# First-block small-table ids: one compact load spread over partitions by TensorE into the prod banks, with the wanted-buffer and dense-weight staging rearranged

A Trainium2 kernel in raw Bass, reviewed for correctness before it was run.

## The reference

~~~python
import numpy as np
import jax
import jax.numpy as jnp
def _softmax(x, axis=-1):
    return jax.nn.softmax(x, axis=axis)
def _gelu(x):
    return jax.nn.gelu(x, approximate=True)
def _silu(x):
    return jax.nn.silu(x)
def _sigmoid(x):
    return jax.nn.sigmoid(x)
def _layernorm(x, axis=-1, eps=1e-05):
    m = jnp.mean(x, axis=axis, keepdims=True)
    v = jnp.var(x, axis=axis, keepdims=True)
    return (x - m) / jnp.sqrt(v + eps)
def _scatter_add(tgt, idx, src, axis=0):
    return tgt.at[idx].add(src)
def _segment_sum(src, seg, n):
    return jax.ops.segment_sum(src, seg, n)
kernel_name = 'mk_dlrm_tower_d1_rec_r8_5cd529'
def setup_inputs(seed: int=0):
    np.random.seed(seed)
    _w = jnp.asarray
    def _rec_inputs():
        import jax
        import jax.numpy as jnp
        _tk = jax.random.key(seed)
        ids = jnp.stack([jax.random.randint(jax.random.fold_in(_tk, 200 + f), (2048,), 0, v, jnp.int32) for f, v in enumerate([12500, 1250, 1250, 12500, 125000, 1250, 1250, 12500, 12500, 12500, 1000, 12500, 12500, 1000, 1250, 12500, 1250, 1000, 1250, 1000, 1250, 1000, 1250, 1000, 1000, 1250])], axis=1)
        tbl_0 = 0.05 * jax.random.normal(jax.random.fold_in(_tk, 500 + 0), (12500, 128), jnp.float32)
        tbl_1 = 0.05 * jax.random.normal(jax.random.fold_in(_tk, 500 + 1), (1250, 128), jnp.float32)
        tbl_2 = 0.05 * jax.random.normal(jax.random.fold_in(_tk, 500 + 2), (1250, 128), jnp.float32)
        tbl_3 = 0.05 * jax.random.normal(jax.random.fold_in(_tk, 500 + 3), (12500, 128), jnp.float32)
        tbl_4 = 0.05 * jax.random.normal(jax.random.fold_in(_tk, 500 + 4), (125000, 128), jnp.float32)
        tbl_5 = 0.05 * jax.random.normal(jax.random.fold_in(_tk, 500 + 5), (1250, 128), jnp.float32)
        tbl_6 = 0.05 * jax.random.normal(jax.random.fold_in(_tk, 500 + 6), (1250, 128), jnp.float32)
        tbl_7 = 0.05 * jax.random.normal(jax.random.fold_in(_tk, 500 + 7), (12500, 128), jnp.float32)
        tbl_8 = 0.05 * jax.random.normal(jax.random.fold_in(_tk, 500 + 8), (12500, 128), jnp.float32)
        tbl_9 = 0.05 * jax.random.normal(jax.random.fold_in(_tk, 500 + 9), (12500, 128), jnp.float32)
        tbl_10 = 0.05 * jax.random.normal(jax.random.fold_in(_tk, 500 + 10), (1000, 128), jnp.float32)
        tbl_11 = 0.05 * jax.random.normal(jax.random.fold_in(_tk, 500 + 11), (12500, 128), jnp.float32)
        tbl_12 = 0.05 * jax.random.normal(jax.random.fold_in(_tk, 500 + 12), (12500, 128), jnp.float32)
        tbl_13 = 0.05 * jax.random.normal(jax.random.fold_in(_tk, 500 + 13), (1000, 128), jnp.float32)
        tbl_14 = 0.05 * jax.random.normal(jax.random.fold_in(_tk, 500 + 14), (1250, 128), jnp.float32)
        tbl_15 = 0.05 * jax.random.normal(jax.random.fold_in(_tk, 500 + 15), (12500, 128), jnp.float32)
        tbl_16 = 0.05 * jax.random.normal(jax.random.fold_in(_tk, 500 + 16), (1250, 128), jnp.float32)
        tbl_17 = 0.05 * jax.random.normal(jax.random.fold_in(_tk, 500 + 17), (1000, 128), jnp.float32)
        tbl_18 = 0.05 * jax.random.normal(jax.random.fold_in(_tk, 500 + 18), (1250, 128), jnp.float32)
        tbl_19 = 0.05 * jax.random.normal(jax.random.fold_in(_tk, 500 + 19), (1000, 128), jnp.float32)
        tbl_20 = 0.05 * jax.random.normal(jax.random.fold_in(_tk, 500 + 20), (1250, 128), jnp.float32)
        tbl_21 = 0.05 * jax.random.normal(jax.random.fold_in(_tk, 500 + 21), (1000, 128), jnp.float32)
        tbl_22 = 0.05 * jax.random.normal(jax.random.fold_in(_tk, 500 + 22), (1250, 128), jnp.float32)
        tbl_23 = 0.05 * jax.random.normal(jax.random.fold_in(_tk, 500 + 23), (1000, 128), jnp.float32)
        tbl_24 = 0.05 * jax.random.normal(jax.random.fold_in(_tk, 500 + 24), (1000, 128), jnp.float32)
        tbl_25 = 0.05 * jax.random.normal(jax.random.fold_in(_tk, 500 + 25), (1250, 128), jnp.float32)
        _rk = jax.random.fold_in(_tk, 7)
        r_dense_features = -0.000520686 + 1.00062 * jax.random.normal(jax.random.fold_in(_rk, 101), (2048, 128), jnp.float32)
        W_top1 = 0.0405887 * jax.random.normal(jax.random.fold_in(_tk, 801), (607, 512), jnp.float32)
        W_top2 = 0.0441942 * jax.random.normal(jax.random.fold_in(_tk, 802), (512, 256), jnp.float32)
        W_top3 = 0.0625 * jax.random.normal(jax.random.fold_in(_tk, 803), (256, 1), jnp.float32)
        b_top1 = jnp.zeros((512,), jnp.float32)
        b_top2 = jnp.zeros((256,), jnp.float32)
        return (r_dense_features, ids, tbl_0, tbl_1, tbl_2, tbl_3, tbl_4, tbl_5, tbl_6, tbl_7, tbl_8, tbl_9, tbl_10, tbl_11, tbl_12, tbl_13, tbl_14, tbl_15, tbl_16, tbl_17, tbl_18, tbl_19, tbl_20, tbl_21, tbl_22, tbl_23, tbl_24, tbl_25, W_top1, b_top1, W_top2, b_top2, W_top3)
    r_dense_features, ids, tbl_0, tbl_1, tbl_2, tbl_3, tbl_4, tbl_5, tbl_6, tbl_7, tbl_8, tbl_9, tbl_10, tbl_11, tbl_12, tbl_13, tbl_14, tbl_15, tbl_16, tbl_17, tbl_18, tbl_19, tbl_20, tbl_21, tbl_22, tbl_23, tbl_24, tbl_25, W_top1, b_top1, W_top2, b_top2, W_top3 = _rec_inputs()
    def _L0_rec_setup():
        import jax, jax.numpy as jnp
        import numpy as np
        F = 26
        key = jax.random.key(seed)
        k1, k2 = jax.random.split(key)
        B, D = (2048, 128)
        dense_features = jax.random.normal(k1, (B, D), dtype=jnp.float32)
        sparse_features = jax.random.normal(k2, (B, F, D), dtype=jnp.float32)
        return {'dense_features': dense_features, 'sparse_features': sparse_features}
    _L0_rec_all = _L0_rec_setup()
    _L0_rec_in = {k: v for k, v in _L0_rec_all.items() if k in ()}
    del _L0_rec_all
    return {'r_dense_features': r_dense_features, 'ids': ids, 'tbl_0': tbl_0, 'tbl_1': tbl_1, 'tbl_2': tbl_2, 'tbl_3': tbl_3, 'tbl_4': tbl_4, 'tbl_5': tbl_5, 'tbl_6': tbl_6, 'tbl_7': tbl_7, 'tbl_8': tbl_8, 'tbl_9': tbl_9, 'tbl_10': tbl_10, 'tbl_11': tbl_11, 'tbl_12': tbl_12, 'tbl_13': tbl_13, 'tbl_14': tbl_14, 'tbl_15': tbl_15, 'tbl_16': tbl_16, 'tbl_17': tbl_17, 'tbl_18': tbl_18, 'tbl_19': tbl_19, 'tbl_20': tbl_20, 'tbl_21': tbl_21, 'tbl_22': tbl_22, 'tbl_23': tbl_23, 'tbl_24': tbl_24, 'tbl_25': tbl_25, 'W_top1': W_top1, 'b_top1': b_top1, 'W_top2': W_top2, 'b_top2': b_top2, 'W_top3': W_top3}
def reference(r_dense_features, ids, tbl_0, tbl_1, tbl_2, tbl_3, tbl_4, tbl_5, tbl_6, tbl_7, tbl_8, tbl_9, tbl_10, tbl_11, tbl_12, tbl_13, tbl_14, tbl_15, tbl_16, tbl_17, tbl_18, tbl_19, tbl_20, tbl_21, tbl_22, tbl_23, tbl_24, tbl_25, W_top1, b_top1, W_top2, b_top2, W_top3):
    import jax
    import jax.numpy as jnp
    def _L0_rec_ref(dense_features, sparse_features):
        import jax, jax.numpy as jnp
        import numpy as np
        F = 26
        B, D = dense_features.shape
        combined = jnp.concatenate((dense_features[:, None, :], sparse_features), axis=1)
        interactions = jnp.einsum('bfd,bgd->bfg', combined, combined)
        iu, ju = jnp.triu_indices(F + 1, k=1)
        interactions_flat = interactions[:, iu, ju]
        return jnp.concatenate((dense_features, interactions_flat), axis=1)
    e = jnp.stack([tbl_0[ids[:, 0]], tbl_1[ids[:, 1]], tbl_2[ids[:, 2]], tbl_3[ids[:, 3]], tbl_4[ids[:, 4]], tbl_5[ids[:, 5]], tbl_6[ids[:, 6]], tbl_7[ids[:, 7]], tbl_8[ids[:, 8]], tbl_9[ids[:, 9]], tbl_10[ids[:, 10]], tbl_11[ids[:, 11]], tbl_12[ids[:, 12]], tbl_13[ids[:, 13]], tbl_14[ids[:, 14]], tbl_15[ids[:, 15]], tbl_16[ids[:, 16]], tbl_17[ids[:, 17]], tbl_18[ids[:, 18]], tbl_19[ids[:, 19]], tbl_20[ids[:, 20]], tbl_21[ids[:, 21]], tbl_22[ids[:, 22]], tbl_23[ids[:, 23]], tbl_24[ids[:, 24]], tbl_25[ids[:, 25]]], axis=1)
    z = _L0_rec_ref(r_dense_features, e)
    z = z.reshape(z.shape[0], -1)
    h = jnp.concatenate([z, r_dense_features], axis=1)
    h = jnp.maximum(h @ W_top1 + b_top1, 0.0)
    h = jnp.maximum(h @ W_top2 + b_top2, 0.0)
    y = h @ W_top3
    return y
_drawn_inputs = setup_inputs
def setup_inputs(seed=0):
    import zlib
    import numpy as np
    out = dict(_drawn_inputs(seed))
    spreads = {'b_top1': (0.0, 0.1), 'b_top2': (0.0, 0.1)}
    factors = {}
    for name, (base, spread) in spreads.items():
        noise = np.random.default_rng([zlib.crc32(name.encode()), seed]).standard_normal(out[name].shape)
        drawn = base * np.exp(spread * noise) if base else spread * noise
        out[name] = jnp.asarray(drawn.astype(out[name].dtype))
    for name, factor in factors.items():
        out[name] = (out[name] * factor).astype(out[name].dtype)
    return out
~~~

## The kernel before

This version passed the check below.

~~~python
import numpy as np
import concourse.bass as bass
from concourse import mybir
from contextlib import ExitStack
F32 = mybir.dt.float32
F32R = mybir.dt.float32r
I32 = mybir.dt.int32
ALU = mybir.AluOpType
ACT = mybir.ActivationFunctionType
P = 128
D = 128
BATCH = 2048
TILES = BATCH // P
LAST = TILES - 1
JT = 2
BLOCKS = TILES // JT
BS = JT * P
N_TABLES = 26
SMALL = (10, 13, 17, 19, 21, 23, 24, 25)
SMALL_ROWS = (1000,) * 7 + (1250,)
LARGE = tuple(f for f in range(N_TABLES) if f not in SMALL)
CP = 125
CH = tuple(r // CP for r in SMALL_ROWS)
CH_AT = tuple(sum(CH[:k]) for k in range(len(CH)))
MAX_CH = max(CH)
NS, NG = len(SMALL), len(LARGE)
SLOTS = 1 + NS + NG
ORDER = (0,) + tuple(1 + f for f in SMALL) + tuple(1 + f for f in LARGE)
LOOKUPS = BLOCKS * NS
GS = 4
GROUPS = P // GS
BANK = 512
SEGS = 4
SEG_GROUPS = GROUPS // SEGS
BANK_GROUPS = 4
SEG_BANKS = SEG_GROUPS // BANK_GROUPS
W = P // GS
FT = P * W
OWN = (GS - 1) * W + SLOTS
FEAT_TILES = 4
TB = 4
CHUNK = tuple((g, min(TB, NG - g)) for g in range(0, NG, TB))
NC = len(CHUNK)
SLOTS_OF_ROWS = 6
TURNS_AT = ((0,), (1,), (2,), tuple(range(3, NC)))
PAIRS = SLOTS * (SLOTS - 1) // 2
DELTAS = PAIRS // SLOTS
XW = SLOTS + DELTAS
PC = 3
PR = PAIRS // PC
H1, H2 = 512, 256
N1, N2 = H1 // P, H2 // P
WHOLE_FIRST = (1, 3, 5, 7)
WANTED = 8
DENSE = 4
def lookup_at(t, s):
    u = SEGS * (t % 2) + s
    return (t // 2 + 1) * NS + u if u < NS and t // 2 + 1 < BLOCKS else None
def arrivals(q):
    return sum(16 * CHUNK[i % NC][1] for i in range(q % SLOTS_OF_ROWS, q + 1, SLOTS_OF_ROWS))
def tower_program(nc, gather_ids, small_ids, dense_cols, dense_rows, small_tables, large_tables,
                  w_pairs, w_dense, w_dense2, w2, w3, b1, b2, y):
    ctx = ExitStack()
    with ctx:
        def sb(name, shape, dt=F32):
            return ctx.enter_context(nc.sbuf_tensor(name, shape, dt))
        def sem(name):
            return ctx.enter_context(nc.semaphore(name))
        rows = sb("rows", [P, SLOTS_OF_ROWS, TB * D])
        feats = sb("feats", [P, FEAT_TILES * FT])
        onehot = [sb(f"onehot{i}", [CP, MAX_CH, BS], F32R) for i in range(2)]
        table_hi = sb("table_hi", [CP, sum(CH) * D], F32R)
        table_lo = sb("table_lo", [CP, sum(CH) * D], F32R)
        wanted = [sb(f"wanted{i}", [P, BS], I32) for i in range(WANTED)]
        row_no_i = sb("row_no_i", [CP, sum(sorted(set(CH)))], I32)
        row_no = sb("row_no", [CP, sum(sorted(set(CH)))])
        one = sb("one", [CP, 1])
        ids = sb("ids", [P, TILES, NG], I32)
        ident = sb("ident", [P, P])
        diag = [sb(f"diag{i}", [P, GROUPS * SLOTS]) for i in range(2)]
        table = sb("table", [P, W * XW])
        pairs = sb("pairs", [P, PAIRS])
        pairs_t = sb("pairs_t", [PR, PC * P])
        dense = [sb(f"dense{i}", [P, P]) for i in range(DENSE)]
        w1_sb = sb("w1_sb", [P, (PC + 1) * H1])
        w_add = sb("w_add", [P, H1])
        w2_sb = sb("w2_sb", [P, N1 * H2])
        w3_sb = sb("w3_sb", [P, N2])
        b1_sb = sb("b1_sb", [P, N1])
        b2_sb = sb("b2_sb", [P, N2])
        h1 = sb("h1", [P, N1 * P])
        h2 = sb("h2", [P, N2 * P])
        y_sb = sb("y_sb", [1, 2 * P])
        turn = [ctx.enter_context(nc.psum_tensor(f"turn{i}", [P, BANK], F32)) for i in range(2)]
        prod = [ctx.enter_context(nc.psum_tensor(f"prod{i}", [P, SEG_BANKS * BANK], F32)) for i in range(2)]
        look = ctx.enter_context(nc.psum_tensor("look", [P, BANK], F32))
        mlp = ctx.enter_context(nc.psum_tensor("mlp", [P, BANK], F32))
        ids_first_in = sem("ids_first_in")
        ids_rest_in = sem("ids_rest_in")
        gathered = [sem(f"gathered{i}") for i in range(SLOTS_OF_ROWS)]
        wanted_in = [sem(f"wanted_in{i}") for i in range(WANTED)]
        raw_in = [sem(f"raw_in{i}") for i in range(NS)]
        dense_in = [sem(f"dense_in{i}") for i in range(DENSE)]
        w_dense_in = sem("w_dense_in")
        w_in = sem("w_in")
        w1_ready = sem("w1_ready")
        ident_zero = sem("ident_zero")
        ident_ready = sem("ident_ready")
        row_no_made = sem("row_no_made")
        one_made = sem("one_made")
        diag_ready = sem("diag_ready")
        row_no_ready = sem("row_no_ready")
        pads_ready = sem("pads_ready")
        hi_ready = [sem(f"hi_ready{i}") for i in range(NS)]
        lo_ready = [sem(f"lo_ready{i}") for i in range(NS)]
        onehot_ready = sem("onehot_ready")
        look_full = sem("look_full")
        look_read = sem("look_read")
        turn_full = sem("turn_full")
        turn_read = sem("turn_read")
        dense_placed = sem("dense_placed")
        prod_full = sem("prod_full")
        prod_read = sem("prod_read")
        table_made = sem("table_made")
        table_wrapped = sem("table_wrapped")
        pairs_made = sem("pairs_made")
        pairs_turned = sem("pairs_turned")
        pairs_t_ready = sem("pairs_t_ready")
        l1_full = sem("l1_full")
        h1_ready = sem("h1_ready")
        l2_full = sem("l2_full")
        h2_ready = sem("h2_ready")
        l3_full = sem("l3_full")
        y_ready = sem("y_ready")
        y_stored = [sem(f"y_stored{i}") for i in range(2)]
        tail_l1_full = sem("tail_l1_full")
        tail_h1_ready = [sem(f"tail_h1_ready{i}") for i in range(2)]
        tail_l2_full = sem("tail_l2_full")
        tail_h2_ready = [sem(f"tail_h2_ready{i}") for i in range(2)]
        def slots_of(t):
            return feats[:, t % FEAT_TILES * FT:(t % FEAT_TILES + 1) * FT].rearrange("d (b w) -> d w b", w=W)
        def raw_table(k):
            if CH[k] == MAX_CH:
                return table[0:CP, 0:CH[k] * D]
            return feats[0:CP, 2 * FT + k * CH[k] * D:2 * FT + (k + 1) * CH[k] * D]
        def part_of(part, k):
            return part[:, CH_AT[k] * D:(CH_AT[k] + CH[k]) * D]
        def row_nos_at(h):
            return sum(x for x in set(CH) if x < h)
        def tail_bank(n):
            return prod[n // SEG_BANKS][:, (n % SEG_BANKS) * BANK:(n % SEG_BANKS) * BANK + P]
        def look_bank(v):
            return mlp if v < NS and v % 2 else look
        block = ctx.enter_context(nc.Block())
        @block.sync
        def _(sp):
            def load_wanted(v):
                if v >= WANTED:
                    sp.wait_ge(onehot_ready, v - WANTED + 1)
                sp.dma_start(wanted[v % WANTED][:, :],
                             small_ids[v // NS:v // NS + 1, v % NS, :].broadcast_to([P, BS]))\
                    .then_inc(wanted_in[v % WANTED], 16)
            def load_table(k):
                src = small_tables[k].rearrange("(p c) d -> p (c d)", c=CH[k])
                for a, b in ((0, 112), (112, CP)):
                    sp.dma_start(raw_table(k)[a:b, :], src[a:b, :]).then_inc(raw_in[k], 16)
            def load_dense(t):
                if t >= DENSE:
                    sp.wait_ge(l1_full, t - DENSE + 1)
                sp.dma_start(dense[t % DENSE][:, :], dense_rows[t]).then_inc(dense_in[t % DENSE], 16)
            def store_result(t):
                sp.wait_ge(y_ready, t + 1)
                sp.dma_start(y[t:t + 1, :], y_sb[:, (t % 2) * P:(t % 2 + 1) * P]).then_inc(y_stored[t % 2], 16)
            for k in range(NS):
                load_wanted(k)
                load_table(k)
                if k == 3:
                    load_dense(0)
            sp.dma_start(w1_sb[:, PC * H1:], w_dense).then_inc(w_dense_in, 16)
            sp.dma_start(w_add[:, :], w_dense2).then_inc(w_dense_in, 16)
            for v in range(NS, NS + WANTED - 1):
                load_wanted(v)
            load_dense(1)
            sp.dma_start(w1_sb[0:PR, 0:PC * H1].rearrange("p (c n) -> p c n", c=PC),
                         w_pairs.rearrange("c p n -> p c n")).then_inc(w_in, 16)
            sp.dma_start(w2_sb[:, :].rearrange("p (c n) -> p c n", c=N1),
                         w2.rearrange("(c p) n -> p c n", c=N1)).then_inc(w_in, 16)
            sp.dma_start(w3_sb[:, :], w3).then_inc(w_in, 16)
            sp.dma_start(b1_sb[:, :], b1).then_inc(w_in, 16)
            sp.dma_start(b2_sb[:, :], b2).then_inc(w_in, 16)
            for t in range(TILES):
                for s in range(SEGS):
                    v = lookup_at(t, s)
                    if v is not None and v + WANTED - 1 < LOOKUPS:
                        load_wanted(v + WANTED - 1)
                    if s == 1 and t + 2 < TILES:
                        load_dense(t + 2)
                    if s == 1 and t >= 2:
                        store_result(t - 2)
            store_result(TILES - 2)
            store_result(TILES - 1)
            for i in range(2):
                sp.wait_ge(y_stored[i], 16 * TILES // 2)
        @block.gpsimd
        def _(gp):
            for h in sorted(set(CH)):
                gp.iota(row_no_i[:, row_nos_at(h):row_nos_at(h) + h], pattern=[[1, h]], base=0, channel_multiplier=h)\
                    .then_inc(row_no_made, 1)
            gp.memset(ident[:, :], 0.0).then_inc(ident_zero, 1)
            gp.wait_ge(ident_zero, 1)
            gp.affine_select(out=ident[:, :], in_=ident[:, :], compare_op=ALU.not_equal, fill=1.0,
                             base=0, pattern=[[-1, P]], channel_multiplier=1).then_inc(ident_ready, 1)
            gp.wait_ge(ids_first_in, 16)
            for t in range(TILES):
                if t == 1:
                    gp.wait_ge(ids_rest_in, 16)
                for k, (g, m) in enumerate(CHUNK):
                    q = NC * t + k
                    if q >= SLOTS_OF_ROWS:
                        gp.wait_ge(turn_full, q - SLOTS_OF_ROWS + 1)
                    for f in range(m):
                        gp.indirect_dma_start(rows[:, q % SLOTS_OF_ROWS, f * D:(f + 1) * D], None, large_tables[g + f],
                                              bass.IndirectOffsetOnAxis(ap=ids[:, t, g + f:g + f + 1], axis=0))\
                            .then_inc(gathered[q % SLOTS_OF_ROWS], 16)
        @block.scalar
        def _(act):
            def round_table(k):
                act.wait_ge(raw_in[k], 32)
                nc.scalar.activation(part_of(table_hi, k), raw_table(k), ACT.Copy).then_inc(hi_ready[k], 1)
            def empty_lookup(v):
                act.wait_ge(look_full, v + 1)
                if v == NS:
                    act.wait_ge(pads_ready, FEAT_TILES)
                at = v // NS % 2 * JT * FT
                nc.scalar.activation(feats[:, at:at + JT * FT].rearrange("d (b w) -> d w b", w=W)[:, 1 + v % NS, :],
                                     look_bank(v)[:, 0:BS], ACT.Copy)\
                    .then_inc(look_read, 1)
            def empty_turn(t, k):
                q, (g, m) = NC * t + k, CHUNK[k]
                act.wait_ge(turn_full, q + 1)
                nc.scalar.activation(slots_of(t)[:, 1 + NS + g:1 + NS + g + m, :],
                                     turn[q % 2][:, 0:m * P].rearrange("d (f b) -> d f b", f=m), ACT.Copy)\
                    .then_inc(turn_read, 1)
            def place_dense(t):
                act.wait_ge(dense_in[t % DENSE], 16 * (t // DENSE + 1))
                nc.scalar.activation(slots_of(t)[:, 0, :].rearrange("d (n s) -> d n s", s=GS),
                                     dense[t % DENSE][:, :].rearrange("d (s n) -> d n s", s=GS), ACT.Copy)\
                    .then_inc(dense_placed, 1)
            def read_products(t, s):
                act.wait_ge(prod_full, SEGS * t + s + 1)
                if s == 0 and t >= 2:
                    act.wait_ge(table_made, t - 1)
                for i in range(GS):
                    last = nc.scalar.activation(
                        diag[t % 2][W * i:W * i + SLOTS, s * SEG_GROUPS * SLOTS:(s + 1) * SEG_GROUPS * SLOTS],
                        prod_part(prod[s % 2], i), ACT.Copy)
                last.then_inc(prod_read, 1)
            def copy_pairs(t, bank=mlp):
                act.wait_ge(pairs_turned, t + 1)
                nc.scalar.activation(pairs_t[:, :], bank[0:PR, 0:PC * P], ACT.Copy).then_inc(pairs_t_ready, 1)
            def copy_result(t):
                act.wait_ge(l3_full, t + 1)
                if t >= 2:
                    act.wait_ge(y_stored[t % 2], 16 * (t // 2))
                nc.scalar.activation(y_sb[:, (t % 2) * P:(t % 2 + 1) * P], mlp[0:1, 0:P], ACT.Copy).then_inc(y_ready, 1)
            act.dma_start(ids[:, 0, :], gather_ids[0]).then_inc(ids_first_in, 16)
            act.dma_start(ids[:, 1:, :], gather_ids[1:].rearrange("t p n -> p t n")).then_inc(ids_rest_in, 16)
            act.wait_ge(one_made, 1)
            nc.scalar.activation(y_sb[0:1, 0:1], one[0:1, :], ACT.Relu)
            round_table(0)
            round_table(2)
            empty_lookup(0)
            round_table(1)
            empty_lookup(1)
            round_table(4)
            empty_lookup(2)
            empty_turn(0, 0)
            round_table(3)
            empty_lookup(3)
            place_dense(0)
            round_table(6)
            empty_lookup(4)
            empty_turn(0, 1)
            round_table(5)
            empty_lookup(5)
            empty_turn(0, 2)
            empty_lookup(6)
            empty_turn(0, 3)
            round_table(7)
            empty_lookup(7)
            empty_turn(0, 4)
            act.wait_ge(diag_ready, 2)
            for t in range(LAST):
                for s in range(SEGS):
                    read_products(t, s)
                    if s == 0 and t >= 2:
                        copy_result(t - 2)
                    if t + 1 < TILES:
                        for k in TURNS_AT[s]:
                            empty_turn(t + 1, k)
                        if s == 1:
                            place_dense(t + 1)
                    if (v := lookup_at(t, s)) is not None:
                        empty_lookup(v)
                    if s == 1 and t >= 1:
                        copy_pairs(t - 1)
            read_products(LAST, 0)
            copy_result(LAST - 2)
            read_products(LAST, 1)
            copy_pairs(LAST - 1)
            read_products(LAST, 2)
            read_products(LAST, 3)
            act.wait_ge(l1_full, LAST)
            for n in range(N1):
                last = nc.scalar.activation(h1[:, n * P:(n + 1) * P], mlp[:, n * P:(n + 1) * P], ACT.Relu,
                                            bias=b1_sb[:, n:n + 1])
            last.then_inc(h1_ready, 1)
            copy_pairs(LAST, look)
            for n in range(0, N1, 2):
                act.wait_ge(tail_l1_full, n + 1)
                nc.scalar.activation(h1[:, n * P:(n + 1) * P], tail_bank(n), ACT.Relu, bias=b1_sb[:, n:n + 1])\
                    .then_inc(tail_h1_ready[0], 1)
            copy_result(LAST - 1)
            act.wait_ge(tail_l2_full, 1)
            nc.scalar.activation(h2[:, 0:P], turn[0][:, 0:P], ACT.Relu, bias=b2_sb[:, 0:1])\
                .then_inc(tail_h2_ready[0], 1)
            copy_result(LAST)
        @block.vector
        def _(dve):
            def one_hot(v):
                dve.wait_ge(wanted_in[v % WANTED], 16 * (v // WANTED + 1))
                if v >= 2:
                    dve.wait_ge(look_full, v - 1)
                h = CH[v % NS]
                for c in range(row_nos_at(h), row_nos_at(h) + h):
                    made = nc.vector.tensor_scalar(onehot[v % 2][:, c - row_nos_at(h), :], wanted[v % WANTED][0:CP, :],
                                                   row_no[:, c:c + 1], None, ALU.is_equal)
                made.then_inc(onehot_ready, 1)
            def second_part(k):
                dve.wait_ge(hi_ready[k], 1)
                nc.vector.tensor_tensor(part_of(table_lo, k), raw_table(k), part_of(table_hi, k).bitcast(F32),
                                        ALU.subtract).then_inc(lo_ready[k], 1)
            def make_table(t):
                dve.wait_ge(prod_read, SEGS * (t + 1))
                if t:
                    dve.wait_ge(pairs_made, t)
                by_row = table[:, :].rearrange("p (i x) -> p i x", x=XW)
                nc.vector.transpose(by_row[:, :, 0:SLOTS].rearrange("p i j -> p j i"),
                                    diag[t % 2][:, :].rearrange("p (n j) -> p j n", j=SLOTS)).then_inc(table_made, 1)
                dve.wait_ge(table_made, t + 1)
                wrapped = slice(SLOTS - DELTAS, SLOTS)
                nc.vector.tensor_copy(by_row[:, wrapped, SLOTS:XW], by_row[:, wrapped, 0:DELTAS])\
                    .then_inc(table_wrapped, 1)
                dve.wait_ge(table_wrapped, t + 1)
                if t:
                    dve.wait_ge(pairs_turned, t)
                after = bass.AP(tensor=table[:, :].tensor, offset=1, ap=[[W * XW, P], [XW + 1, SLOTS], [1, DELTAS]])
                nc.vector.tensor_copy(pairs[:, :].rearrange("p (i k) -> p i k", k=DELTAS), after)\
                    .then_inc(pairs_made, 1)
            def finish(out, bank, bias, n):
                return nc.vector.tensor_scalar(out[:, n * P:(n + 1) * P], bank, bias[:, n:n + 1], 0.0, ALU.add, ALU.max)
            def finish_first_layer(t):
                dve.wait_ge(l1_full, t + 1)
                for n in range(N1):
                    last = finish(h1, mlp[:, n * P:(n + 1) * P], b1_sb, n)
                last.then_inc(h1_ready, 1)
            def finish_second_layer(t):
                dve.wait_ge(l2_full, t + 1)
                for n in range(N2):
                    last = finish(h2, mlp[:, n * P:(n + 1) * P], b2_sb, n)
                last.then_inc(h2_ready, 1)
            for i in range(2):
                nc.vector.memset(slots_of(i)[:, SLOTS:W, :], 0.0).then_inc(pads_ready, 1)
            nc.vector.memset(one[:, :], 1.0).then_inc(one_made, 1)
            dve.wait_ge(row_no_made, len(set(CH)))
            nc.vector.tensor_copy(row_no[:, :], row_no_i[:, :]).then_inc(row_no_ready, 1)
            dve.wait_ge(row_no_ready, 1)
            for k in range(NS):
                one_hot(k)
                if k not in WHOLE_FIRST:
                    second_part(k)
            second_part(1)
            one_hot(NS)
            second_part(3)
            second_part(5)
            second_part(7)
            for k in range(NS):
                dve.wait_ge(lo_ready[k], 1)
            dve.wait_ge(look_full, NS)
            for i in range(2, FEAT_TILES):
                nc.vector.memset(slots_of(i)[:, SLOTS:W, :], 0.0).then_inc(pads_ready, 1)
            for i in range(2):
                nc.vector.memset(diag[i][:, :], 0.0).then_inc(diag_ready, 1)
            dve.wait_ge(w_dense_in, 32)
            nc.vector.tensor_tensor(w1_sb[:, PC * H1:], w1_sb[:, PC * H1:], w_add[:, :], ALU.add).then_inc(w1_ready, 1)
            for t in range(TILES):
                for s in range(SEGS):
                    v = lookup_at(t, s)
                    if v is not None and v + 1 < LOOKUPS:
                        one_hot(v + 1)
                    if s == 0 and t >= 1:
                        make_table(t - 1)
                        if t == 1:
                            dve.wait_ge(w_in, 5 * 16)
                    if s == 2 and 1 <= t < LAST:
                        finish_first_layer(t - 1)
                    if s == 3 and 1 <= t < LAST:
                        finish_second_layer(t - 1)
            make_table(LAST)
            finish_second_layer(LAST - 1)
            for n in range(1, N1, 2):
                dve.wait_ge(tail_l1_full, n + 1)
                finish(h1, tail_bank(n), b1_sb, n).then_inc(tail_h1_ready[1], 1)
            dve.wait_ge(tail_l2_full, 2)
            finish(h2, turn[1][:, 0:P], b2_sb, 1).then_inc(tail_h2_ready[1], 1)
        @block.tensor
        def _(pe):
            def look_up(v):
                k = v % NS
                if v == k and k in WHOLE_FIRST:
                    pe.wait_ge(raw_in[k], 32)
                elif v == k or v == NS + k and k in WHOLE_FIRST:
                    pe.wait_ge(hi_ready[k], 1)
                    pe.wait_ge(lo_ready[k], 1)
                pe.wait_ge(onehot_ready, v + 1)
                if v >= NS:
                    pe.wait_ge(look_read, v)
                elif v >= 2:
                    pe.wait_ge(look_read, v - 1)
                if v == k and k in WHOLE_FIRST:
                    for c in range(CH[k]):
                        last = nc.tensor.matmul(look_bank(v)[:, 0:BS], raw_table(k)[:, c * D:(c + 1) * D],
                                                onehot[v % 2][:, c, :].bitcast(F32), start=(c == 0), stop=(c == CH[k] - 1))
                else:
                    for c in range(CH[k]):
                        for part in (table_hi, table_lo):
                            last = nc.tensor.matmul(look_bank(v)[:, 0:BS], part_of(part, k)[:, c * D:(c + 1) * D],
                                                    onehot[v % 2][:, c, :], start=(c == 0 and part is table_hi),
                                                    stop=(c == CH[k] - 1 and part is table_lo))
                last.then_inc(look_full, 1)
            def turn_rows(t, k):
                q, (g, m) = NC * t + k, CHUNK[k]
                pe.wait_ge(gathered[q % SLOTS_OF_ROWS], arrivals(q))
                if q >= 2:
                    pe.wait_ge(turn_read, q - 1)
                for f in range(m):
                    last = nc.tensor.transpose(turn[q % 2][:, f * P:(f + 1) * P],
                                               rows[:, q % SLOTS_OF_ROWS, f * D:(f + 1) * D], ident[:, :])
                last.then_inc(turn_full, 1)
            def products(t, s):
                m = SEGS * t + s
                if m == 2 * SEGS:
                    pe.wait_ge(pads_ready, FEAT_TILES)
                if s == 0:
                    pe.wait_ge(turn_read, NC * (t + 1))
                    pe.wait_ge(look_read, NS * (t // 2 + 1))
                    pe.wait_ge(dense_placed, t + 1)
                if m >= 2:
                    pe.wait_ge(prod_read, m - 1)
                for g in range(SEG_GROUPS):
                    at = t % FEAT_TILES * FT + (s * SEG_GROUPS + g) * P
                    own = feats[:, at:at + OWN]
                    group = feats[:, at:at + P]
                    to = (g // BANK_GROUPS) * BANK + (g % BANK_GROUPS) * GS * SLOTS
                    last = nc.tensor.matmul(prod[s % 2][0:OWN, to:to + GS * SLOTS], own,
                                            group.rearrange("d (s w) -> d s w", w=W)[:, :, 0:SLOTS],
                                            start=True, stop=True)
                last.then_inc(prod_full, 1)
            def turn_pairs(t, bank=mlp):
                pe.wait_ge(pairs_made, t + 1)
                if t and bank is mlp:
                    pe.wait_ge(y_ready, t)
                for c in range(PC):
                    last = nc.tensor.transpose(bank[0:PR, c * P:(c + 1) * P], pairs[:, c * PR:(c + 1) * PR], ident[:, :])
                last.then_inc(pairs_turned, 1)
            def first_layer(t):
                pe.wait_ge(pairs_t_ready, t + 1)
                pe.wait_ge(dense_in[t % DENSE], 16 * (t // DENSE + 1))
                for n in range(N1):
                    for c in range(PC):
                        nc.tensor.matmul(mlp[:, n * P:(n + 1) * P], w1_sb[0:PR, c * H1 + n * P:c * H1 + (n + 1) * P],
                                         pairs_t[:, c * P:(c + 1) * P], start=(c == 0), stop=False)
                    last = nc.tensor.matmul(mlp[:, n * P:(n + 1) * P],
                                            w1_sb[:, PC * H1 + n * P:PC * H1 + (n + 1) * P],
                                            dense[t % DENSE][:, :], start=False, stop=True)
                last.then_inc(l1_full, 1)
            def second_layer(t):
                pe.wait_ge(h1_ready, t + 1)
                for n in range(N2):
                    for c in range(N1):
                        last = nc.tensor.matmul(mlp[:, n * P:(n + 1) * P],
                                                w2_sb[:, c * H2 + n * P:c * H2 + (n + 1) * P],
                                                h1[:, c * P:(c + 1) * P], start=(c == 0), stop=(c == N1 - 1))
                last.then_inc(l2_full, 1)
            def third_layer(t):
                pe.wait_ge(h2_ready, t + 1)
                for c in range(N2):
                    last = nc.tensor.matmul(mlp[0:1, 0:P], w3_sb[:, c:c + 1], h2[:, c * P:(c + 1) * P],
                                            start=(c == 0), stop=(c == N2 - 1))
                last.then_inc(l3_full, 1)
            pe.wait_ge(ident_ready, 1)
            pe.wait_ge(pads_ready, 2)
            for k in range(NS):
                look_up(k)
                if 1 <= k <= NC:
                    turn_rows(0, k - 1)
            for t in range(LAST):
                for s in range(SEGS):
                    products(t, s)
                    if s == 0 and t >= 2:
                        third_layer(t - 2)
                    if t + 1 < TILES:
                        for k in TURNS_AT[s]:
                            turn_rows(t + 1, k)
                    if (v := lookup_at(t, s)) is not None:
                        look_up(v)
                    if t == 1 and s == 1:
                        pe.wait_ge(w1_ready, 1)
                        pe.wait_ge(w_in, 5 * 16)
                    if s == 1 and t >= 1:
                        turn_pairs(t - 1)
                    if s == 2 and t >= 1:
                        first_layer(t - 1)
                    if s == 3 and t >= 1:
                        second_layer(t - 1)
            products(LAST, 0)
            third_layer(LAST - 2)
            products(LAST, 1)
            turn_pairs(LAST - 1)
            products(LAST, 2)
            products(LAST, 3)
            first_layer(LAST - 1)
            last_dense = dense[LAST % DENSE]
            pe.wait_ge(dense_in[LAST % DENSE], 16 * TILES // DENSE)
            pe.wait_ge(prod_read, SEGS * TILES)
            for n in range(N1):
                nc.tensor.matmul(tail_bank(n), w1_sb[:, PC * H1 + n * P:PC * H1 + (n + 1) * P], last_dense[:, :],
                                 start=True, stop=False)
            turn_pairs(LAST, look)
            second_layer(LAST - 1)
            pe.wait_ge(pairs_t_ready, TILES)
            for n in range(N1):
                for c in range(PC):
                    last = nc.tensor.matmul(tail_bank(n), w1_sb[0:PR, c * H1 + n * P:c * H1 + (n + 1) * P],
                                            pairs_t[:, c * P:(c + 1) * P], start=False, stop=(c == PC - 1))
                last.then_inc(tail_l1_full, 1)
            third_layer(LAST - 1)
            for n in range(N2):
                for c in range(N1):
                    pe.wait_ge(tail_h1_ready[c % 2], c // 2 + 1)
                    last = nc.tensor.matmul(turn[n][:, 0:P], w2_sb[:, c * H2 + n * P:c * H2 + (n + 1) * P],
                                            h1[:, c * P:(c + 1) * P], start=(c == 0), stop=(c == N1 - 1))
                last.then_inc(tail_l2_full, 1)
            pe.wait_ge(y_ready, LAST)
            for c in range(N2):
                pe.wait_ge(tail_h2_ready[c], 1)
                last = nc.tensor.matmul(mlp[0:1, 0:P], w3_sb[:, c:c + 1], h2[:, c * P:(c + 1) * P],
                                        start=(c == 0), stop=(c == N2 - 1))
            last.then_inc(l3_full, 1)
def prod_part(buf, i):
    return buf[W * i:W * i + SLOTS, :].rearrange("p (k r) -> p k r", k=SEG_BANKS)[:, :, 0:BANK_GROUPS * GS * SLOTS]\
        .rearrange("p k (g r) -> p k g r", g=BANK_GROUPS)[:, :, :, i * SLOTS:(i + 1) * SLOTS]
def kernel(**inputs):
    import concourse.bacc as bacc
    from concourse import mybir as _mybir
    from concourse.bass_utils import run_bass_kernel_spmd
    arr = {k: np.ascontiguousarray(v) for k, v in inputs.items()}
    ids, x, w1 = arr["ids"], arr["r_dense_features"], arr["W_top1"]
    by_column = ids.reshape(TILES, GS, GROUPS, N_TABLES).transpose(0, 2, 1, 3).reshape(TILES, P, N_TABLES)
    x_column = x.reshape(TILES, GS, GROUPS, D).transpose(0, 2, 1, 3).reshape(BLOCKS, BS, D)
    first = np.arange(SLOTS).repeat(DELTAS)
    second = (first + np.tile(np.arange(1, DELTAS + 1), SLOTS)) % SLOTS
    a, c = np.array(ORDER)[first], np.array(ORDER)[second]
    lo, hi = np.minimum(a, c), np.maximum(a, c)
    pair_row = D + lo * SLOTS - lo * (lo + 1) // 2 + hi - lo - 1
    feeds = {
        "gather_ids": by_column[:, :, list(LARGE)],
        "small_ids": by_column.reshape(BLOCKS, BS, N_TABLES)[:, :, list(SMALL)].transpose(0, 2, 1),
        "dense_cols": x_column.transpose(0, 2, 1),
        "dense_rows": x.reshape(TILES, P, D).transpose(0, 2, 1),
        **{f"tbl_{f}": arr[f"tbl_{f}"] for f in range(N_TABLES)},
        "w_pairs": w1[pair_row].reshape(PC, PR, H1),
        "w_dense": w1[:D],
        "w_dense2": w1[D + PAIRS:],
        "w2": arr["W_top2"],
        "w3": arr["W_top3"].reshape(N2, P).T,
        "b1": arr["b_top1"].reshape(N1, P).T,
        "b2": arr["b_top2"].reshape(N2, P).T,
    }
    feeds = {f"in_{k}": np.ascontiguousarray(v) for k, v in feeds.items()}
    nc = bacc.Bacc("TRN2", target_bir_lowering=False, num_devices=1)
    ap = {k: nc.dram_tensor(k, v.shape, _mybir.dt.from_np(v.dtype), kind="ExternalInput").ap()
          for k, v in feeds.items()}
    y = nc.dram_tensor("out_y", (TILES, P), F32, kind="ExternalOutput").ap()
    tower_program(nc, ap["in_gather_ids"], ap["in_small_ids"], ap["in_dense_cols"], ap["in_dense_rows"],
                  [ap[f"in_tbl_{f}"] for f in SMALL], [ap[f"in_tbl_{f}"] for f in LARGE],
                  ap["in_w_pairs"], ap["in_w_dense"], ap["in_w_dense2"], ap["in_w2"], ap["in_w3"],
                  ap["in_b1"], ap["in_b2"], y)
    r = run_bass_kernel_spmd(nc, [feeds], core_ids=[0])
    return r.results[0]["out_y"].reshape(BATCH, 1)
~~~

## The change

The eight broadcast loads that brought the first block's small-table ids to all partitions are replaced by one compact load of an 8 by 256 tile. VectorE converts it to fp32, and TensorE spreads each row to 125 partitions by multiplying with a broadcast identity column. The results land in the `prod` banks, which are idle until the first products, and `one_hot` reads them there. The `wanted` buffers then serve only later blocks, and `h1` doubles as the landing buffer for the second dense weight, so SBUF use stays level.

~~~diff
--- before.py
+++ after.py
@@ -71,8 +71,10 @@
         onehot = [sb(f"onehot{i}", [CP, MAX_CH, BS], F32R) for i in range(2)]
         table_hi = sb("table_hi", [CP, sum(CH) * D], F32R)
         table_lo = sb("table_lo", [CP, sum(CH) * D], F32R)
         wanted = [sb(f"wanted{i}", [P, BS], I32) for i in range(WANTED)]
+        first_ids = sb("first_ids", [NS, BS], I32)
+        first_ids_f = sb("first_ids_f", [NS, BS])
         row_no_i = sb("row_no_i", [CP, sum(sorted(set(CH)))], I32)
         row_no = sb("row_no", [CP, sum(sorted(set(CH)))])
         one = sb("one", [CP, 1])
         ids = sb("ids", [P, TILES, NG], I32)
@@ -82,9 +84,8 @@
         pairs = sb("pairs", [P, PAIRS])
         pairs_t = sb("pairs_t", [PR, PC * P])
         dense = [sb(f"dense{i}", [P, P]) for i in range(DENSE)]
         w1_sb = sb("w1_sb", [P, (PC + 1) * H1])
-        w_add = sb("w_add", [P, H1])
         w2_sb = sb("w2_sb", [P, N1 * H2])
         w3_sb = sb("w3_sb", [P, N2])
         b1_sb = sb("b1_sb", [P, N1])
         b2_sb = sb("b2_sb", [P, N2])
@@ -98,8 +99,11 @@
         ids_first_in = sem("ids_first_in")
         ids_rest_in = sem("ids_rest_in")
         gathered = [sem(f"gathered{i}") for i in range(SLOTS_OF_ROWS)]
         wanted_in = [sem(f"wanted_in{i}") for i in range(WANTED)]
+        first_ids_in = sem("first_ids_in")
+        first_ids_ready = sem("first_ids_ready")
+        first_ids_spread = sem("first_ids_spread")
         raw_in = [sem(f"raw_in{i}") for i in range(NS)]
         dense_in = [sem(f"dense_in{i}") for i in range(DENSE)]
         w_dense_in = sem("w_dense_in")
         w_in = sem("w_in")
@@ -148,15 +152,17 @@
         def row_nos_at(h):
             return sum(x for x in set(CH) if x < h)
         def tail_bank(n):
             return prod[n // SEG_BANKS][:, (n % SEG_BANKS) * BANK:(n % SEG_BANKS) * BANK + P]
+        def spread_ids(k):
+            return prod[k // 4][0:CP, k % 4 * BS:(k % 4 + 1) * BS]
         def look_bank(v):
             return mlp if v < NS and v % 2 else look
         block = ctx.enter_context(nc.Block())
         @block.sync
         def _(sp):
             def load_wanted(v):
-                if v >= WANTED:
+                if v >= NS + WANTED:
                     sp.wait_ge(onehot_ready, v - WANTED + 1)
                 sp.dma_start(wanted[v % WANTED][:, :],
                              small_ids[v // NS:v // NS + 1, v % NS, :].broadcast_to([P, BS]))\
                     .then_inc(wanted_in[v % WANTED], 16)
@@ -170,15 +176,15 @@
                 sp.dma_start(dense[t % DENSE][:, :], dense_rows[t]).then_inc(dense_in[t % DENSE], 16)
             def store_result(t):
                 sp.wait_ge(y_ready, t + 1)
                 sp.dma_start(y[t:t + 1, :], y_sb[:, (t % 2) * P:(t % 2 + 1) * P]).then_inc(y_stored[t % 2], 16)
+            sp.dma_start(first_ids[:, :], small_ids[0]).then_inc(first_ids_in, 16)
             for k in range(NS):
-                load_wanted(k)
                 load_table(k)
                 if k == 3:
                     load_dense(0)
             sp.dma_start(w1_sb[:, PC * H1:], w_dense).then_inc(w_dense_in, 16)
-            sp.dma_start(w_add[:, :], w_dense2).then_inc(w_dense_in, 16)
+            sp.dma_start(h1[:, :], w_dense2).then_inc(w_dense_in, 16)
             for v in range(NS, NS + WANTED - 1):
                 load_wanted(v)
             load_dense(1)
             sp.dma_start(w1_sb[0:PR, 0:PC * H1].rearrange("p (c n) -> p c n", c=PC),
@@ -327,14 +333,19 @@
             copy_result(LAST)
         @block.vector
         def _(dve):
             def one_hot(v):
-                dve.wait_ge(wanted_in[v % WANTED], 16 * (v // WANTED + 1))
+                if v < NS:
+                    dve.wait_ge(first_ids_spread, v + 1)
+                    wants = spread_ids(v)
+                else:
+                    dve.wait_ge(wanted_in[v % WANTED], 16 * ((v - NS) // WANTED + 1))
+                    wants = wanted[v % WANTED][0:CP, :]
                 if v >= 2:
                     dve.wait_ge(look_full, v - 1)
                 h = CH[v % NS]
                 for c in range(row_nos_at(h), row_nos_at(h) + h):
-                    made = nc.vector.tensor_scalar(onehot[v % 2][:, c - row_nos_at(h), :], wanted[v % WANTED][0:CP, :],
+                    made = nc.vector.tensor_scalar(onehot[v % 2][:, c - row_nos_at(h), :], wants,
                                                    row_no[:, c:c + 1], None, ALU.is_equal)
                 made.then_inc(onehot_ready, 1)
             def second_part(k):
                 dve.wait_ge(hi_ready[k], 1)
@@ -373,8 +384,10 @@
                 nc.vector.memset(slots_of(i)[:, SLOTS:W, :], 0.0).then_inc(pads_ready, 1)
             nc.vector.memset(one[:, :], 1.0).then_inc(one_made, 1)
             dve.wait_ge(row_no_made, len(set(CH)))
             nc.vector.tensor_copy(row_no[:, :], row_no_i[:, :]).then_inc(row_no_ready, 1)
+            dve.wait_ge(first_ids_in, 16)
+            nc.vector.tensor_copy(first_ids_f[:, :], first_ids[:, :]).then_inc(first_ids_ready, 1)
             dve.wait_ge(row_no_ready, 1)
             for k in range(NS):
                 one_hot(k)
                 if k not in WHOLE_FIRST:
@@ -391,9 +404,9 @@
                 nc.vector.memset(slots_of(i)[:, SLOTS:W, :], 0.0).then_inc(pads_ready, 1)
             for i in range(2):
                 nc.vector.memset(diag[i][:, :], 0.0).then_inc(diag_ready, 1)
             dve.wait_ge(w_dense_in, 32)
-            nc.vector.tensor_tensor(w1_sb[:, PC * H1:], w1_sb[:, PC * H1:], w_add[:, :], ALU.add).then_inc(w1_ready, 1)
+            nc.vector.tensor_tensor(w1_sb[:, PC * H1:], w1_sb[:, PC * H1:], h1[:, :], ALU.add).then_inc(w1_ready, 1)
             for t in range(TILES):
                 for s in range(SEGS):
                     v = lookup_at(t, s)
                     if v is not None and v + 1 < LOOKUPS:
@@ -498,8 +511,12 @@
                     last = nc.tensor.matmul(mlp[0:1, 0:P], w3_sb[:, c:c + 1], h2[:, c * P:(c + 1) * P],
                                             start=(c == 0), stop=(c == N2 - 1))
                 last.then_inc(l3_full, 1)
             pe.wait_ge(ident_ready, 1)
+            pe.wait_ge(first_ids_ready, 1)
+            for k in range(NS):
+                nc.tensor.matmul(spread_ids(k), ident[0:NS, k:k + 1].broadcast_to([NS, CP]), first_ids_f[:, :],
+                                 start=True, stop=True).then_inc(first_ids_spread, 1)
             pe.wait_ge(pads_ready, 2)
             for k in range(NS):
                 look_up(k)
                 if 1 <= k <= NC:
~~~

## The check

The check is the build for the chip, then a run in the instruction-level simulator with its race detector on. The run must end, and the outputs must be finite and agree with the reference within bounds. The ways it can end:

A. it passes
B. a data race: two accesses to the same memory (SBUF, PSUM or DRAM) that nothing orders, a PSUM bank conflict among them
C. a semaphore race: a wait that different increments can meet, or an increment or clear that is not ordered with a wait and can change what the wait sees
D. deadlock or hang: instructions wait on each other for ever, whether the build finds the cycle, the simulator stops, or the run times out
E. NaN or inf turns up in an output or on the way
F. wrong values: finite, but they differ from the reference by more than the check allows
G. a read of memory that was never written or still holds another tile's data, or an access out of bounds
H. the build refuses the kernel: no space, an operand or instruction that the hardware rules do not allow, or a check of the builder such as low-precision accumulation
I. the chip stops the program with an error

## The review, before the run

**PSUM `prod`, new use (least trust).** `spread_ids(k)` is `prod[k // 4][0:CP, k % 4 * BS:(k % 4 + 1) * BS]`. With BS = 256 and BANK = 512, two values of k share each 2 KiB bank: (0,1), (2,3), (4,5) and (6,7). TensorE issues all eight matmuls with no wait between them, and each one does `.then_inc(first_ids_spread, 1)`.

VectorE enters `one_hot(0)` on `dve.wait_ge(first_ids_spread, v + 1)`, which here means 1. That value says only that matmul 0 is done. Matmul 1 writes columns 256–511 of the same bank on the same partitions 0–124, and nothing orders it against VectorE's reads of columns 0–255.

The overlap also happens in time. VectorE is already parked on the wait: its copy into `first_ids_f` released TensorE, and `row_no_ready` comes from an earlier instruction of its own. Matmul 1 follows matmul 0 directly and streams 256 fp32 columns. `one_hot(0)` issues eight PSUM reads of 256 elements each, several hundred nanoseconds apiece. The Trainium skill's PSUM page says that a TensorE write and a VectorE read of one bank and quadrant collide even at disjoint columns, and that guarding must be by bank.

The other rows are safe:
- `one_hot(1)` waits for 2, and both writers of that bank are then done.
- From v = 2 on, `dve.wait_ge(look_full, v - 1)` requires look-up 0. TensorE issues it after all eight spreads, so every later read is ordered.

The exposed pair is therefore read 0 against write 1. The old code gave each concurrent reader a bank of its own (`look_bank` alternates, `tail_bank` has one bank per n), so it never met this case.

**`prod` handed to `products`.** `products(0, 0)` and `products(0, 1)` have no `prod_read` wait. TensorE has by then passed `pe.wait_ge(onehot_ready, v + 1)` for v = 7, so all spread reads are finished. Safe.

**Accumulation bits.** Each spread is a single `start=True, stop=True` matmul. A later start clears bits in the bank, not data. `products` already packs several groups in a bank this way. Safe.

**Spread operands.** `ident` is covered by `ident_ready`, and `first_ids_f` by `first_ids_ready`. K = 8, M = 125 and N = 256 fit. The stationary operand is a step-0 column, which is unusual but within an access pattern. Ids below 1250 times 1.0 plus zeros are exact, so `is_equal` still works. Both conversions are in range.

**`first_ids`.** `small_ids[0]` is [8, 256] int32, matching the tile. There is one DMA, 16 counts, and a wait for 16. Safe.

**`wanted` counts.** Loads now start at v = 8. Loads 8–14 and 15 are the first use of their slots, so `if v >= NS + WANTED` correctly skips the wait. Load 16 waits for `onehot_ready` 9, which is `one_hot(8)`, the last reader of slot 0. The wait `16 * ((v - NS) // WANTED + 1)` gives 16 for v = 8..15 and 32 for v = 16..23, matching the loads per slot. Safe.

**`h1` as staging.** `w_dense2` is [128, 512], the shape of `h1`. The add waits `w_dense_in` 32. The first later write of `h1` is `finish_first_layer(0)`, behind `l1_full`, which TensorE reaches only after `w1_ready`. Safe.

**Deadlock.** TensorE waits on `first_ids_ready`, VectorE on `first_ids_in` and then `first_ids_spread`. No cycle; SP waits on less than before.

**Space and rules.** Two 1 KiB buffers replace one of 2 KiB. PSUM stays at eight banks. The `tensor_scalar` has one PSUM tensor input and an SBUF pointer scalar, which is allowed.

What remains open is whether the checker judges PSUM by bank or by exact bytes. By bank, the version fails early, at the first one-hot.

Chances: A 23%, B 67%, C 1%, D 1%, E 1%, F 2%, G 1%, H 3%, I 1%.
Forecast: B.

## The result

The version failed with a data race.

~~~text
PsumBankConflict: PSUM bank conflict (core 0): DVE READ(prod0) and the earlier PE WRITE(prod0) both use PSUM bank 2, partitions 0-31, and nothing orders them: the earlier instruction is PE instruction #2 and engine DVE is only synchronized with PE instructions through #1. Two engines may not access one 2048-byte PSUM bank within the same 32-partition quadrant at the same time, reads included and whether or not their bytes overlap (here partitions 0-124 on PE and 0-124 on DVE): the bank is one single-ported RAM per partition and the hardware does not arbitrate. On trn2 the NEFF runs to completion and NRT reports TRAINIUM_NC_ERROR_TYPE_PSUM_COLLISION (NRT_EXEC_COMPLETED_WITH_ERR, code 1004), a colliding read can return corrupted data and a colliding Activation or DVE write is mostly dropped; measured for every pairing of a PE write, an Activation read or write and a DVE read or write in one block, clean across quadrants and across banks. Order the two with a semaphore wait, or put them on different banks. (neuron-cc's scheduler fences such pairs, in a pass concourse does not run; Tile serializes the accesses to each PSUM bank.)
Prior Instruction I-2906 :  PE Matmult out=[dt.float32@prod0_set+256:[[1024, 125], [1, 256]]] in=[dt.float32@first_ids_f_set:[[256, 8], [1, 256]], dt.float32@ident_set+1:[[128, 8], [0, 125]]] start_tensor_calc=True stop_tensor_calc=True tile_size=(32, 128) tile_position=(0, 0)  update:S[first_ids_spread]++1
Current Instruction I-1969 : DVE TensorScalarPtr wait:S[first_ids_spread]>=1 out=[dt.float32r@onehot0_set:[[2560, 125], [1, 256]]] in=[dt.float32@prod0_set:[[1024, 125], [1, 256]], dt.float32@row_no_set:[[18, 125], [1, 1]]] op0=AluOpType.is_equal reverse0=False op1=AluOpType.bypass reverse1=False apply_transpose=False is_tensor_scalar_addr=False is_scalar_tensor_tensor=False is_tensor_tensor_scan=False negate_second_output=False 
~~~

## The repair

A later version passed the same check. Against the failing version:

~~~diff
--- before.py
+++ after.py
@@ -335,7 +335,7 @@
         def _(dve):
             def one_hot(v):
                 if v < NS:
-                    dve.wait_ge(first_ids_spread, v + 1)
+                    dve.wait_ge(first_ids_spread, v // 2 * 2 + 2)
                     wants = spread_ids(v)
                 else:
                     dve.wait_ge(wanted_in[v % WANTED], 16 * ((v - NS) // WANTED + 1))
~~~

## Why

The fault lies in the granularity of the signal from TensorE to VectorE. `spread_ids(k)` returns `prod[k // 4][0:CP, k % 4 * BS:(k % 4 + 1) * BS]`. BS is 256 fp32 columns and a bank holds 512, so k = 0 and k = 1 fill the two halves of the first bank of `prod[0]`.

The TensorE loop issues all eight spread matmuls with no wait between them, and each carries `.then_inc(first_ids_spread, 1)`. VectorE enters `one_hot(0)` on `dve.wait_ge(first_ids_spread, v + 1)`, which is 1. That value is reached when the k = 0 matmul is done, and it says nothing about k = 1.

The tool's two instructions can be counted out:
- The prior one writes `prod0_set+256` with stationary operand `ident_set+1`. That is the spread of k = 1.
- The current one waits for `S[first_ids_spread]>=1`, reads `prod0_set` at its start, writes `onehot0_set` and takes `row_no_set` at its start. That is the first `tensor_scalar` of `one_hot(0)`: CH[0] is 8, and `row_nos_at(8)` is 0.

"PE instruction #2" against "through #1" is the same pair, the second matmul against the first. The bank is number 2 because `turn0` and `turn1` take one bank each before `prod0`. The bytes do not overlap: the read covers columns 0–255 and the write 256–511. The message says that overlap of bytes does not matter.

The later trips were already ordered. `one_hot(1)` waits for 2. From v = 2 on, `dve.wait_ge(look_full, v - 1)` needs the first look-up, which TensorE issues after all eight spreads. The only unordered pair is read 0 against write 1.

The repair changes one line to `dve.wait_ge(first_ids_spread, v // 2 * 2 + 2)`. For v = 0..7 this gives 2, 2, 4, 4, 6, 6, 8, 8. A reader now starts only when both writers of its bank are done. The highest value, 8, equals the number of increments, and no spread matmul waits on a one-hot, so the wait can be met.

This is a cure. The increments sit on the matmuls themselves and all come from TensorE, so the count 2 means that both halves of the first bank are written. VectorE may still read that bank while TensorE writes the next pair, because those are different banks.

Only v = 0 needed the new value. For odd v it is unchanged, and for v = 2, 4 and 6 it is larger, but the `look_full` wait already covered those trips. The rest of the change (the compact load, the renumbered `wanted` waits, `h1` as landing buffer) is left as it was by the repair, and the repaired version passes with all of it.

The evidence does not show how far the two accesses would overlap in time. The message reports the missing order and gives no timing.

## On a chip

Yes, if the two accesses overlap in time. The Trainium skill's PSUM page reports that a TensorE write and a VectorE read in one bank and quadrant raise a collision error (status 1004) even at disjoint columns, and that colliding reads mostly get wrong data, which here could give wrong one-hots for the first small table in the first block. No chip run of this kernel is shown.

## The review in hindsight

The review was right on the letter and on the pair. The deciding step was to set the bank size beside the semaphore step: "With BS = 256 and BANK = 512, two values of k share each 2 KiB bank", followed by the wait value 1 for v = 0. It also closed v = 1 and v ≥ 2 correctly, so "The exposed pair is therefore read 0 against write 1" matches the tool's two instructions.

One weakness remains. It left 23% for a pass and named as open whether the checker judges by bank, although ending B of the check names a PSUM bank conflict and the PSUM page it relied on states the bank-and-quadrant rule plainly.

Its remark "The old code gave each concurrent reader a bank of its own" holds for reads that run beside TensorE writes, but is not the whole contrast. The old code also puts several results in one bank, for instance the four outputs of `first_layer` in `mlp`. There the reader waits for `last.then_inc(l1_full, 1)`, which signals once, after the last write. The contrast there is one increment per matmul against one increment after the last write of the bank.

## What to carry to other kernels

When several matmul outputs are packed into one PSUM bank and quadrant, TensorE issues them with no wait for the reader between them, and each raises the semaphore, compute which outputs share the 2 KiB bank and a quadrant, and make the reader wait at least for the last of those writes; check too that later writers of that bank and quadrant wait for the reader. Disjoint columns do not help, because TensorE and VectorE may not use the same bank and quadrant at once. Check each reader on its own: here the first was exposed, while `look_full` already ordered the trips from the third on.
